# A change to a kernel

A Trainium2 kernel in Tile for eight cores. Each change is traced through the code before it is run; then its result is given, and at the end why.

## The inputs

From the reference program:

~~~python
kernel_name = 'mk_macaron_d1_jaxref_r8_cf4d0b'
~~~

The reference program's inputs, by name, type and shape, before any split over the cores:

~~~text
L0_attn_x: bfloat16 [32, 256, 128]
L0_attn_Wq: bfloat16 [128, 256]
L0_attn_Wk: bfloat16 [128, 256]
L0_attn_Wv: bfloat16 [128, 128]
L0_attn_Wo: bfloat16 [128, 128]
L0_ffn_W1: bfloat16 [128, 512]
L0_ffn_b1: bfloat16 [512]
L0_ffn_A1: bfloat16 [3, 128, 8]
L0_ffn_B1: bfloat16 [3, 8, 512]
L0_ffn_R1: bfloat16 [128, 3]
L0_ffn_W2: bfloat16 [512, 128]
L0_ffn_b2: bfloat16 [128]
L0_ffn_A2: bfloat16 [3, 512, 8]
L0_ffn_B2: bfloat16 [3, 8, 128]
L0_ffn_R2: bfloat16 [512, 3]
~~~

## The kernel

This version passes the check below.

~~~python
from contextlib import ExitStack
import concourse.bass as bass
from concourse import mybir
from concourse.libnrt import (
    PhysicalAddress,
    get_dma_mask_from_physical,
    logical_to_physical_core_id,
)
ACT = mybir.ActivationFunctionType
ALU = mybir.AluOpType
AX = mybir.AxisListType
F32 = mybir.dt.float32
BF16 = mybir.dt.bfloat16
NB = 4
EPS_LN = 1e-5
EPS_Z = 1e-12
def input_shard_spec():
    return {"L0_attn_x": (("core_a", "core_b", "hbm"), None, None)}
LAT = {"PE": 220, "ACT": 150, "DVE": 130, "POOL": 150, "SP": 0}
class Task:
    def __init__(self, gen, prio, t=0.0):
        self.gen, self.prio, self.t = gen, prio, t
        self.end = t
        self.eng = None
        self.req = None
class Flow:
    def __init__(self, slots, weight):
        self.free, self.ev, self.tasks = {}, {}, []
        self.slots, self.count, self.weight = slots, {}, weight
        self.cur = None
        self.log = []
    def add(self, gen, prio, t=0.0):
        task = Task(gen, prio, t)
        self.tasks.append(task)
    def post(self, key, extra=0.0):
        self.ev[key] = self.cur.t + extra
    def rel(self, tag, n):
        self.ev[(tag, n)] = self.cur.t
    def _next(self, task, val=None):
        self.cur = task
        try:
            task.req = task.gen.send(val)
        except StopIteration:
            self.tasks.remove(task)
    def _start(self, task):
        kind, arg = task.req
        if kind == "wait":
            return (max(task.t, self.ev[arg]), None) if arg in self.ev else None
        if kind == "get":
            n = self.count.get(arg, 0)
            if n < self.slots[arg]:
                return task.t, n
            old = (arg, n - self.slots[arg])
            return (max(task.t, self.ev[old]), n) if old in self.ev else None
        best = None
        for e, d in arg.items():
            ready = task.t - (LAT[e] - 60 if task.eng == e and e == "POOL" else 0)
            if task.eng == e == "PE":
                ready = task.t - 200
            at = max(ready, self.free.get(e, 0.0))
            if best is None or at + d < best[2]:
                best = (at, e, at + d)
        return best[0], best[1]
    def run(self):
        for task in list(self.tasks):
            self._next(task)
        while self.tasks:
            pick = None
            for task in list(self.tasks):
                while task in self.tasks and task.req[0] == "wait" and task.req[1] in self.ev:
                    t = self.ev[task.req[1]]
                    if t > task.t:
                        task.t, task.eng = t, None
                    self._next(task)
                if task not in self.tasks:
                    continue
                got = self._start(task)
                if got is None:
                    continue
                key = (got[0] + self.weight * task.prio, task.prio)
                if pick is None or key < pick[0]:
                    pick = (key, task, got)
            assert pick is not None, [t.req for t in self.tasks]
            _, task, (at, val) = pick
            kind, arg = task.req
            self.log.append((at, task.t, kind, val, arg, task.gen.__name__, task.prio))
            if kind == "get":
                self.count[arg] = val + 1
                if at > task.t:
                    task.t, task.eng = at, None
            else:
                task.end = at + arg[val]
                self.free[val] = task.end
                task.t = task.end + LAT[val]
                task.eng = val
            self._next(task, val)
def op(**durs):
    return ("op", durs)
def get(tag):
    return ("get", tag)
def wait(*key):
    return ("wait", key)
def kernel(tc, ins, outs):
    nc = tc.nc
    out = outs[0]
    x_in = ins["L0_attn_x"]
    with ExitStack() as st:
        cst = st.enter_context(tc.tile_pool(name="cst", bufs=1))
        per = st.enter_context(tc.tile_pool(name="per", bufs=1))
        apool = st.enter_context(tc.tile_pool(name="apool", bufs=8))
        psS = st.enter_context(tc.tile_pool(name="psS", bufs=2, space=bass.MemoryType.PSUM))
        psH = st.enter_context(tc.tile_pool(name="psH", bufs=2, space=bass.MemoryType.PSUM))
        psM = st.enter_context(tc.tile_pool(name="psM", bufs=1, space=bass.MemoryType.PSUM))
        psY = st.enter_context(tc.tile_pool(name="psY", bufs=1, space=bass.MemoryType.PSUM))
        def tile_S():
            return psS.tile([128, 1024], F32, name="S", tag="S")
        def tile_H():
            return psH.tile([128, 512], F32, name="H", tag="H")
        mbank = psM.tile([128, 4, 128], F32, name="mbank")
        def tile_M(i, dt):
            v = mbank[:, i % 4, :]
            return v.bitcast(BF16) if dt == BF16 else v
        flow = Flow({"S": 2, "H": 2, "M": 4, "Y": 1, "A": 8}, 150.0)
        xb = [cst.tile([128, 2, 128], BF16, name=f"xb{b}") for b in range(NB)]
        def load_x(b):
            nc.sync.dma_start(out=xb[b][:], in_=x_in[b].rearrange("(p j) d -> p j d", j=2))
        raw1 = cst.tile([128, 27], BF16, name="raw1")
        raww1 = cst.tile([128, 512], BF16, name="raww1")
        rawqk = cst.tile([128, 512], BF16, name="rawqk")
        rawv = cst.tile([128, 128], BF16, name="rawv")
        ra1 = cst.tile([128, 27], BF16, name="ra1")
        w1 = cst.tile([128, 512], BF16, name="w1")
        ra2 = cst.tile([128, 4, 27], BF16, name="ra2")
        w2 = cst.tile([128, 4, 128], BF16, name="w2")
        wqk = cst.tile([128, 512], BF16, name="wqk")
        wv = cst.tile([128, 128], BF16, name="wv")
        wo = cst.tile([128, 128], BF16, name="wo")
        b1z = cst.tile([128, 512], BF16, name="b1z")
        b2z = cst.tile([128, 128], BF16, name="b2z")
        load_x(0)
        nc.scalar.dma_start(out=raw1[:, 0:3], in_=ins["L0_ffn_R1"][:, :])
        nc.sync.dma_start(
            out=raw1[:, 3:27].rearrange("d (e r) -> d e r", e=3),
            in_=ins["L0_ffn_A1"][:, :, :].rearrange("e d r -> d e r"),
        )
        nc.scalar.dma_start(out=raww1[:], in_=ins["L0_ffn_W1"][:, :])
        nc.scalar.preload_act_table_set("natural_log_exp_and_others")
        load_x(1)
        epsl = cst.tile([128, 1], F32, name="epsl")
        nc.vector.memset(epsl[:], EPS_LN)
        idn = cst.tile([128, 128], BF16, name="idn")
        nc.gpsimd.memset(idn[:], 1.0)
        nc.gpsimd.affine_select(idn[:], idn[:], pattern=[[1, 128]], compare_op=ALU.is_equal, fill=0.0, base=0, channel_multiplier=-1)
        nc.vector.memset(b1z[:], 0.0)
        nc.vector.memset(b2z[:], 0.0)
        nc.sync.dma_start(out=b1z[0:24, :], in_=ins["L0_ffn_B1"][:, :, :].rearrange("e r h -> (e r) h"))
        nc.sync.dma_start(out=b1z[24:25, :], in_=ins["L0_ffn_b1"][:].rearrange("(o h) -> o h", o=1))
        load_x(2)
        nc.sync.dma_start(out=ra2[:, :, 0:3], in_=ins["L0_ffn_R2"][:, :].rearrange("(c p) e -> p c e", p=128))
        for e in range(3):
            nc.sync.dma_start(
                out=ra2[:, :, 3 + 8 * e : 11 + 8 * e],
                in_=ins["L0_ffn_A2"][e].rearrange("(c p) r -> p c r", p=128),
            )
        nc.sync.dma_start(out=w2[:], in_=ins["L0_ffn_W2"][:, :].rearrange("(c p) d -> p c d", p=128))
        nc.sync.dma_start(out=b2z[0:24, :], in_=ins["L0_ffn_B2"][:, :, :].rearrange("e r h -> (e r) h"))
        nc.sync.dma_start(out=b2z[24:25, :], in_=ins["L0_ffn_b2"][:].rearrange("(o h) -> o h", o=1))
        nc.sync.dma_start(out=rawqk[:, 0:256], in_=ins["L0_attn_Wq"][:, :])
        nc.sync.dma_start(out=rawqk[:, 256:512], in_=ins["L0_attn_Wk"][:, :])
        nc.sync.dma_start(out=rawv[:], in_=ins["L0_attn_Wv"][:, :])
        load_x(3)
        nc.sync.dma_start(out=wo[:], in_=ins["L0_attn_Wo"][:, :])
        NZ = 2 * NB
        zgs = cst.tile([128, NZ, 2, 128], BF16, name="zgs")
        nc.vector.memset(zgs[:, 0:2, :, 24:128], 0.0)
        cmat = cst.tile([128, 128], BF16, name="cmat")
        nc.vector.tensor_scalar(cmat[:], idn[:], -1.0 / 128.0, None, ALU.add)
        hm = cst.tile([128, 8], F32, name="hm")
        nc.gpsimd.memset(hm[:], 1.0)
        nc.gpsimd.affine_select(hm[:], hm[:], pattern=[[-16, 8]], compare_op=ALU.is_ge, fill=0.0, base=0, channel_multiplier=1)
        nc.gpsimd.affine_select(hm[:], hm[:], pattern=[[16, 8]], compare_op=ALU.is_ge, fill=0.0, base=15, channel_multiplier=-1)
        qz = [cst.tile([128, 2, 8, 256], BF16, name=f"qz{k}") for k in range(2)]
        tri = cst.tile([128, 256], BF16, name="tri")
        nc.gpsimd.memset(tri[:], 1.0)
        nc.gpsimd.affine_select(tri[:], tri[:], pattern=[[1, 256]], compare_op=ALU.is_ge, fill=0.0, base=0, channel_multiplier=-1)
        vaug = [cst.tile([128, 2, 16, 9], BF16, name=f"vaug{k}") for k in range(NB)]
        for k in range(NB):
            nc.gpsimd.memset(vaug[k][:], 1.0)
        nc.gpsimd.memset(zgs[:, 2:NZ, :, 24:128], 0.0)
        nc.gpsimd.memset(qz[1][:], 0.0)
        def mm(o, lhsT, rhs, start, stop):
            nc.tensor.matmul(o, lhsT=lhsT, rhs=rhs, start=start, stop=stop, skip_group_check=True)
        def center(n, parts):
            i = yield get("H")
            p = tile_H()
            src = parts[0][2]
            yield op(PE=n * 0.83)
            mm(p[:, 0:n], cmat[:], src, True, True)
            for dst, (a, b), _, scale in parts:
                e = yield op(ACT=60 + 0.83 * (b - a), DVE=70 + 1.04 * (b - a))
                if e == "ACT":
                    nc.scalar.activation(dst, p[:, a:b], ACT.Copy, scale=scale)
                else:
                    nc.vector.tensor_scalar(dst, p[:, a:b], scale, None, ALU.mult)
            flow.rel("H", i)
        epsname = {}
        def stats(key, src, rs, extra):
            stt = per.tile([128, 2, 6], F32, name=f"stt{key}")
            mv = per.tile([128, 2, 2], F32, name=f"mv{key}")
            ln = per.tile([128, 2], F32, name=f"ln{key}")
            for t in range(2):
                yield op(DVE=202)
                nc.vector.bn_stats(stt[:, t, :], src[:, t, :])
            yield op(DVE=150)
            for t in range(2):
                nc.vector.bn_aggr(mv[:, t, :], stt[:, t, :])
            yield op(ACT=188)
            nc.scalar.activation(ln[:], mv[:, :, 1], ACT.Ln, bias=epsl[:], scale=1.0)
            yield op(ACT=95)
            nc.scalar.activation(rs[:], ln[:], ACT.Exp, scale=-0.5)
            yield from extra(ln)
        def gates(key, g, rs, zg):
            mx = per.tile([128, 2], F32, name=f"mx{key}")
            ee = per.tile([128, 2, 3], F32, name=f"ee{key}")
            sm = per.tile([128, 2], F32, name=f"sm{key}")
            rc = per.tile([128, 2], F32, name=f"rc{key}")
            def wide(v):
                return v[:].unsqueeze(2).to_broadcast([128, 2, 3])
            yield op(DVE=71)
            nc.vector.reduce_max(mx[:], g[:, :, 0:3], axis=AX.X)
            yield op(DVE=75)
            nc.vector.tensor_tensor(ee[:], g[:, :, 0:3], wide(mx), ALU.subtract)
            yield op(DVE=75)
            nc.vector.tensor_tensor(ee[:], ee[:], wide(rs), ALU.mult)
            yield op(ACT=98)
            nc.scalar.activation(ee[:], ee[:], ACT.Exp)
            yield op(DVE=75)
            nc.vector.reduce_sum(sm[:], ee[:], axis=AX.X)
            yield op(DVE=81)
            nc.vector.reciprocal(rc[:], sm[:])
            yield op(DVE=75)
            nc.vector.tensor_tensor(ee[:], ee[:], wide(rc), ALU.mult)
            yield op(DVE=119)
            nc.vector.tensor_tensor(
                zg[:, :, 0:24].rearrange("p t (e r) -> p t e r", e=3),
                g[:, :, 3:27].rearrange("p t (e r) -> p t e r", e=3),
                ee[:].unsqueeze(3).to_broadcast([128, 2, 3, 8]),
                ALU.mult,
            )
        def transposed(key, src0, src1, perm=False):
            i = yield get("M")
            tp = tile_M(i, BF16)
            yield op(PE=140)
            nc.tensor.transpose(tp[:, 0:128], src0, idn[:])
            nc.tensor.transpose(tp[:, 128:256], src1, idn[:])
            o = per.tile([128, 256], BF16, name=f"tr{key}")
            e = yield op(DVE=198, ACT=264)
            if e == "ACT":
                nc.scalar.copy(o[:], tp)
            else:
                nc.vector.tensor_copy(o[:], tp)
            flow.rel("M", i)
            return o
        def relu(h, c2, hp):
            e = yield op(ACT=478, DVE=598)
            o = h[:, 2 * c2 : 2 * c2 + 2, :].rearrange("p a b -> p (a b)")
            if e == "ACT":
                nc.scalar.activation(o, hp, ACT.Relu)
            else:
                nc.vector.tensor_scalar(o, hp, 0.0, None, ALU.max)
        def ffn(key, n, src, dst, done, wide):
            rs = per.tile([128, 2], F32, name=f"rs{key}")
            hr = per.tile([128, 2], F32, name=f"hr{key}")
            zg = zgs[:, n]
            def extra(ln):
                yield op(ACT=95)
                nc.scalar.activation(zg[:, :, 24], ln[:], ACT.Exp, scale=0.5)
                flow.post((key, "rs"))
                yield op(POOL=150)
                nc.gpsimd.tensor_scalar(hr[:], rs[:], 0.5, None, ALU.mult)
                flow.post((key, "hr"))
            flow.add(stats(key, src, rs, extra), flow.cur.prio + 0.1, flow.cur.t)
            flow._next(flow.tasks[-1])
            flow.cur = None
            yield ("wait", "start")
            xT = yield from transposed(key, src[:, 0, :], src[:, 1, :])
            i = yield get("M")
            g = tile_M(i, F32)[:, 0:64].rearrange("p (t c) -> p t c", c=32)
            yield op(PE=50)
            for t in range(2):
                mm(g[:, t, 0:27], xT[:, 128 * t : 128 * t + 128], ra1[:], True, True)
            def base(hp, c2, off):
                for k in range(2):
                    c = 2 * c2 + k
                    mm(hp[:, off + 256 * k : off + 256 * k + 256], w1[:, 128 * c : 128 * c + 128], xT[:], k == 0, False)
            def lora(hp, c2, off):
                for k in range(2):
                    c = 2 * c2 + k
                    mm(hp[:, off + 256 * k : off + 256 * k + 256], b1z[:, 128 * c : 128 * c + 128], zt[:], False, k == 1)
            if wide == "S":
                i0 = yield get("S")
                hp = tile_S()
                yield op(PE=300)
                base(hp, 0, 0)
                yield op(PE=300)
                base(hp, 1, 512)
                flow.cur.t -= 600
            yield ("wait", (key, "rs"))
            yield from gates(key + "a", g, rs, zg)
            flow.rel("M", i)
            zt = yield from transposed(key + "z", zg[:, 0, :], zg[:, 1, :])
            h = per.tile([128, 4, 256], BF16, name=f"h{key}")
            if wide == "H":
                i0 = yield get("H")
                hp = tile_H()
                yield op(PE=300)
                base(hp, 0, 0)
            yield op(PE=300)
            lora(hp, 0, 0)
            pe_t = flow.cur.t
            yield from relu(h, 0, hp[:, 0:512])
            if wide == "H":
                flow.rel("H", i0)
            t_relu0 = flow.cur.t
            flow.cur.t, flow.cur.eng = pe_t, "PE"
            if wide == "H":
                i1 = yield get("H")
                hp = tile_H()
                yield op(PE=600)
                base(hp, 1, 0)
                lora(hp, 1, 0)
                yield from relu(h, 1, hp[:, 0:512])
                flow.rel("H", i1)
            else:
                yield op(PE=300)
                lora(hp, 1, 512)
                yield from relu(h, 1, hp[:, 512:1024])
                flow.rel("S", i0)
            flow.cur.t = max(flow.cur.t, t_relu0)
            i = yield get("M")
            g = tile_M(i, F32)[:, 0:64].rearrange("p (t c) -> p t c", c=32)
            yield op(PE=200)
            for t in range(2):
                for c in range(4):
                    mm(g[:, t, 0:27], h[:, c, 128 * t : 128 * t + 128], ra2[:, c, :], c == 0, c == 3)
            def outbase(o):
                for t in range(2):
                    for c in range(4):
                        mm(o[:, t, :], h[:, c, 128 * t : 128 * t + 128], w2[:, c, :], c == 0 and t == 0, False)
            if wide == "S":
                i2 = yield get("H")
                o = tile_H()[:, 0:256].rearrange("p (t c) -> p t c", c=128)
                yield op(PE=512)
                outbase(o)
                flow.cur.t -= 512
            yield from gates(key + "b", g, rs, zg)
            flow.rel("M", i)
            zt = yield from transposed(key + "y", zg[:, 0, :], zg[:, 1, :])
            if wide == "H":
                i2 = yield get("H")
                o = tile_H()[:, 0:256].rearrange("p (t c) -> p t c", c=128)
                yield op(PE=512)
                outbase(o)
            yield op(PE=128)
            for t in range(2):
                mm(o[:, t, :], zt[:, 128 * t : 128 * t + 128], b2z[:], False, t == 1)
            yield ("wait", (key, "hr"))
            yield op(DVE=420)
            for t in range(2):
                nc.vector.scalar_tensor_tensor(dst[:, t, :], o[:, t, :], hr[:, t : t + 1], src[:, t, :], ALU.mult, ALU.add)
            flow.rel("H", i2)
            flow.post(done)
        kTs = {}
        def copy_any(dst, src, n):
            e = yield op(ACT=60 + 0.83 * n, DVE=70 + 1.04 * n)
            if e == "ACT":
                nc.scalar.copy(dst, src)
            else:
                nc.vector.tensor_copy(dst, src)
        def apre(b, src):
            key = f"A{b}"
            rs = per.tile([128, 2], F32, name=f"rs{key}")
            def none(ln):
                return
                yield
            yield from stats(key, src, rs, none)
            dg = per.tile([128, 2, 128], BF16, name=f"dg{key}")
            yield op(DVE=220)
            for t in range(2):
                nc.vector.tensor_scalar(dg[:, t, :], idn[:], rs[:, t : t + 1], None, ALU.mult)
            i = yield get("H")
            tp = tile_H()
            yield op(PE=140)
            for t in range(2):
                mm(tp[:, 128 * t : 128 * t + 128], src[:, t, :], dg[:, t, :], True, True)
            xT = per.tile([128, 256], BF16, name=f"xT{key}")
            yield from copy_any(
                xT[:].rearrange("d (p j) -> d j p", j=2), tp[:, 0:256].rearrange("d (j p) -> d j p", j=2), 256
            )
            flow.rel("H", i)
            i = yield get("H")
            qp = tile_H()
            yield op(PE=256)
            for hf in range(2):
                mm(qp[:, 256 * hf : 256 * hf + 256], wqk[:, 128 * hf : 128 * hf + 128], xT[:], True, True)
            t_x = flow.cur.t
            qT = per.tile([128, 2, 256], BF16, name=f"qT{key}")
            yield from copy_any(qT[:].rearrange("p a b -> p (a b)"), qp[:, 0:512], 512)
            flow.rel("H", i)
            t_q = flow.cur.t
            z = qz[b % 2]
            def fill():
                if b >= 2:
                    yield wait("Sdone", b - 2)
                if b == 0:
                    for hf in range(2):
                        for h2 in range(4):
                            yield op(DVE=260)
                            for h in (2 * h2, 2 * h2 + 1):
                                nc.vector.tensor_scalar(z[:, hf, h, :], qT[:, hf, :], hm[:, h : h + 1], None, ALU.mult)
                            flow.post(("q", b, hf, h2 // 2))
                else:
                    for h in range(8):
                        yield op(SP=550)
                        nc.sync.dma_start(out=z[16 * h : 16 * h + 16, :, h, :], in_=qT[16 * h : 16 * h + 16, :, :])
                    for hf in range(2):
                        for h2 in range(2):
                            flow.post(("q", b, hf, h2), 2000)
            me = flow.cur
            flow.add(fill(), me.prio, t_q)
            flow._next(flow.tasks[-1])
            flow.cur = me
            me.t, me.eng = t_x, None
            i = yield get("H")
            kp = tile_H()
            yield op(PE=256)
            for hf in range(2):
                mm(kp[:, 256 * hf : 256 * hf + 256], wqk[:, 256 + 128 * hf : 384 + 128 * hf], xT[:], True, True)
            kT = per.tile([128, 2, 256], BF16, name=f"kT{key}")
            yield from copy_any(kT[:].rearrange("p a b -> p (a b)"), kp[:, 0:512], 512)
            kTs[b] = kT
            flow.rel("H", i)
            flow.post(("k", b))
            i = yield get("H")
            vp = tile_H()
            yield op(PE=128)
            for kb in range(2):
                mm(vp[:, 128 * kb : 128 * kb + 128], xT[:, 128 * kb : 128 * kb + 128], wv[:], True, True)
            yield from copy_any(
                vaug[b][:, :, :, 0:8].rearrange("p k h e -> p (k h) e"),
                vp[:, 0:256].rearrange("p (kh e) -> p kh e", e=8),
                256,
            )
            flow.rel("H", i)
            flow.post(("v", b))
        TILES = ((0, 0, 0), (0, 0, 1), (1, 0, 0), (0, 1, 0), (0, 1, 1), (1, 1, 0))
        As = {}
        def squares(b):
            yield wait("k", b)
            kT, z = kTs[b], qz[b % 2]
            for n, (kb, hf, g4) in enumerate(TILES):
                yield wait("q", b, hf, g4 if kb == 0 else 1)
                i = yield get("S")
                S = tile_S()
                yield op(PE=530)
                for s in range(2):
                    o = S[:, 512 * s : 512 * s + 512]
                    if kb == 0:
                        h0 = 4 * g4 + 2 * s
                        mm(o, kT[:, hf, 0:128], z[:, hf, h0 : h0 + 2, :], True, True)
                    else:
                        mm(o, kT[:, hf, 128:256], z[:, hf, 4 * s : 4 * s + 4, 128:256], True, True)
                t_pe = flow.cur.t
                if n == 5:
                    flow.post(("Sdone", b))
                me = flow.cur
                flow.add(square(b, n, S, i), me.prio, t_pe)
                flow._next(flow.tasks[-1])
                flow.cur = me
                me.eng = "PE"
        def square(b, n, S, i):
            kb, hf, g4 = TILES[n]
            ia = yield get("A")
            A = apool.tile([128, 1024], BF16, name="A")
            yield op(ACT=904)
            nc.scalar.activation(A[:], S[:], ACT.Square, scale=0.25, bias=1.0)
            flow.rel("S", i)
            nh = 8 if kb else 4
            yield op(POOL=1033 if kb else 579)
            dg = A[:].rearrange("p (h c) -> p h c", h=nh)[:, :, 0:128]
            nc.gpsimd.affine_select(dg, dg, pattern=[[0, nh], [1, 128]], compare_op=ALU.is_ge, fill=0.0, base=0, channel_multiplier=-1)
            As[b, n] = (A, ia)
            flow.post(("A", b, n))
        def finish(b, x1b, x2b):
            key = f"Y{b}"
            va = vaug[b]
            vf = va[:].rearrange("p k h e -> p k (h e)")
            yield wait("v", b)
            yield wait("A", b, 0)
            iy = yield get("Y")
            yp = psY.tile([128, 512], F32, name="yp", tag="yp")
            y = yp[:, 0:288].rearrange("p (t c) -> p t c", c=144)
            yield op(PE=220)
            mm(y[:, 0, :], tri[:, 0:128], vf[:, 0, :], True, False)
            mm(y[:, 1, :], tri[:, 128:256], vf[:, 0, :], False, False)
            mm(y[:, 1, :], tri[:, 0:128], vf[:, 1, :], False, False)
            for n, (kb, hf, g4) in enumerate(TILES):
                yield wait("A", b, n)
                A, ia = As[b, n]
                yield op(PE=200)
                for i in range(8 if kb else 4):
                    hd = 8 * hf + 4 * g4 + i
                    if kb == 0:
                        for t in range(2):
                            mm(y[:, t, 9 * hd : 9 * hd + 9], A[:, 256 * i + 128 * t : 256 * i + 128 * t + 128], va[:, 0, hd, :], False, False)
                    else:
                        mm(y[:, 1, 9 * hd : 9 * hd + 9], A[:, 128 * i : 128 * i + 128], va[:, 1, hd, :], False, n == 5 and i == 7)
                flow.rel("A", ia)
            flow.post(("AVdone", b))
            y4 = y.rearrange("p t (h e) -> p t h e", e=9)
            rd = per.tile([128, 2, 16], F32, name=f"rd{key}")
            yn = per.tile([128, 2, 128], BF16, name=f"yn{key}")
            yield op(DVE=98)
            nc.vector.tensor_scalar(rd[:], y4[:, :, :, 8], 2.0 * EPS_Z, None, ALU.add)
            yield op(DVE=269)
            nc.vector.reciprocal(rd[:], rd[:])
            yield op(DVE=335)
            nc.vector.tensor_tensor(
                yn[:].rearrange("p t (h e) -> p (t h) e", e=8),
                yp[:, 0:288].rearrange("p (th e) -> p th e", e=9)[:, :, 0:8],
                rd[:].rearrange("p t h -> p (t h)").unsqueeze(2).to_broadcast([128, 32, 8]),
                ALU.mult,
            )
            flow.rel("Y", iy)
            yT = yield from transposed(key, yn[:, 0, :], yn[:, 1, :])
            i = yield get("H")
            o = tile_H()
            yv = yT[:].rearrange("f (p j) -> f j p", j=2)
            yield op(PE=128)
            for j in range(2):
                mm(o[:, 128 * j : 128 * j + 128], yv[:, j, :], wo[:], True, True)
            yield op(DVE=331)
            nc.vector.tensor_tensor(
                x2b[:].rearrange("p t c -> p (t c)"), o[:, 0:256], x1b[:].rearrange("p t c -> p (t c)"), ALU.add
            )
            flow.rel("H", i)
            flow.post(("x2", b))
        x1 = [per.tile([128, 2, 128], BF16, name=f"x1_{b}") for b in range(NB)]
        x2 = [per.tile([128, 2, 128], BF16, name=f"x2_{b}") for b in range(NB)]
        xo = [per.tile([128, 2, 128], BF16, name=f"xo_{b}") for b in range(NB)]
        recv = per.tile([128, NB, 8, 2, 128], BF16, name="recv")
        outv = out.rearrange("(r b) (p j) d -> p r b j d", r=8, j=2)
        with tc.collective(replica_groups=[list(range(8))], shared_outs=[recv[:]], sems=NB) as cc:
            state = {"first": True}
            def ship(b):
                for arm in tc.SwitchCoreId([mybir.EngineType.Pool, mybir.EngineType.SP], n=128):
                    rank = arm.logical % 8
                    p0 = logical_to_physical_core_id(arm.logical - rank, 0)
                    dst = PhysicalAddress.from_phys(p0)
                    if rank == 0:
                        if state["first"]:
                            cc.wait_entry_barrier(synchronizes=[recv[:]])
                        inc = 0
                        for r in range(1, 8):
                            src = logical_to_physical_core_id(arm.logical + r, 0)
                            inc += bin(get_dma_mask_from_physical(src, p0)).count("1")
                        cc.wait_inc(cc.sems[b], inc, acquire=[recv[:, b]])
                        nc.sync.dma_start(out=outv[:, 0, b], in_=xo[b][:])
                        nc.sync.dma_start(out=outv[:, 1:8, b], in_=recv[:, b, 1:8])
                    else:
                        cc.remote_dma(
                            recv[:, b, rank],
                            xo[b][:],
                            remote_sem=cc.sems[b],
                            pid=dst.pnc,
                            routing_id=dst.rid,
                            dma_engine_mask=get_dma_mask_from_physical(int(arm), p0),
                        )
                state["first"] = False
            def first(b):
                yield from ffn(f"F{b}", b, xb[b], x1[b], ("x1", b), "S" if b < 2 else "H")
            def second(b):
                yield wait("x1", b)
                yield from apre(b, x1[b])
            def third(b):
                yield wait("x2", b)
                yield from ffn(f"G{b}", NB + b, x2[b], xo[b], ("xo", b), "S" if b >= 2 else "H")
            def send(b):
                yield wait("xo", b)
                yield wait("A", NB - 1, 5)
                yield op(POOL=600)
                ship(b)
            flow.ev["start"] = 0.0
            flow.add(center(27, ((ra1[:, 0:3], (0, 3), raw1[:], 1.0), (ra1[:, 3:27], (3, 27), raw1[:], 0.125))), -3, 2700)
            flow.add(center(512, ((w1[:], (0, 512), raww1[:], 1.0),)), -2, 3200)
            for b in range(NB):
                flow.add(first(b), b, (2050, 3200, 4700, 8500)[b])
            flow.add(center(512, ((wqk[:], (0, 512), rawqk[:], 1.0),)), -1, 7500)
            flow.add(center(128, ((wv[:], (0, 128), rawv[:], 1.0),)), -1, 7600)
            def scale2():
                yield op(POOL=200)
                nc.gpsimd.tensor_scalar(ra2[:, :, 3:27], ra2[:, :, 3:27], 0.125, None, ALU.mult)
            flow.add(scale2(), -1, 6000)
            for b in range(NB):
                flow.add(second(b), b)
                flow.add(squares(b), b + 0.5)
                flow.add(finish(b, x1[b], x2[b]), b + 0.4)
                flow.add(third(b), 5 + b)
                flow.add(send(b), 20 + b)
            flow.run()
~~~

## The check

Each version is built for the chip and then run in the instruction-level simulator with its race detector on. The run must end, and the outputs must be finite and agree with the reference within bounds. A version can fail by a data race, a semaphore race, a deadlock, NaN or inf, wrong values, a read of memory that it has not written, or a refusal by the build. The simulator fills memory that was never written with NaN and refuses most reads of bytes that still belong to an earlier tile. Tile gives a tile its slot at its first write; tiles of one tag take their slots in the order in which the code first writes them, while other ready work may be reordered; a deadlock over slots is found when the kernel is built.

## Change 1, to the kernel above

~~~diff
--- before.py
+++ after.py
@@ -16,6 +16,14 @@
 EPS_Z = 1e-12
 def input_shard_spec():
     return {"L0_attn_x": (("core_a", "core_b", "hbm"), None, None)}
+TICK = 3413.0
+PRIO = {
+    "first": (0.0, 1.0, 2.0, 3.0),
+    "second": (0.0, 0.9, 1.9, 2.9),
+    "squares": (1.3, 2.3, 3.3, 4.3),
+    "finish": (1.2, 2.2, 3.2, 4.2),
+    "third": (4.0, 5.0, 6.0, 7.0),
+}
 LAT = {"PE": 220, "ACT": 150, "DVE": 130, "POOL": 150, "SP": 0}
 class Task:
     def __init__(self, gen, prio, t=0.0):
@@ -29,6 +37,7 @@
         self.slots, self.count, self.weight = slots, {}, weight
         self.cur = None
         self.log = []
+        self.ticks = {}
     def add(self, gen, prio, t=0.0):
         task = Task(gen, prio, t)
         self.tasks.append(task)
@@ -54,6 +63,8 @@
             return (max(task.t, self.ev[old]), n) if old in self.ev else None
         best = None
         for e, d in arg.items():
+            if e == "PE":
+                d = self.pe(d, max(task.t, self.free.get(e, 0.0)))
             ready = task.t - (LAT[e] - 60 if task.eng == e and e == "POOL" else 0)
             if task.eng == e == "PE":
                 ready = task.t - 200
@@ -61,6 +72,9 @@
             if best is None or at + d < best[2]:
                 best = (at, e, at + d)
         return best[0], best[1]
+    def pe(self, d, at):
+        warm = self.ticks.get(int(at // TICK) - 1, 0) >= 3060
+        return max(d[0] * (0.513 if warm else 0.833), 25.0 * d[1])
     def run(self):
         for task in list(self.tasks):
             self._next(task)
@@ -89,7 +103,12 @@
                 if at > task.t:
                     task.t, task.eng = at, None
             else:
-                task.end = at + arg[val]
+                d = arg[val]
+                if val == "PE":
+                    k = int(at // TICK)
+                    self.ticks[k] = self.ticks.get(k, 0) + d[0]
+                    d = self.pe(d, at)
+                task.end = at + d
                 self.free[val] = task.end
                 task.t = task.end + LAT[val]
                 task.eng = val
@@ -190,11 +209,11 @@
         nc.gpsimd.memset(qz[1][:], 0.0)
         def mm(o, lhsT, rhs, start, stop):
             nc.tensor.matmul(o, lhsT=lhsT, rhs=rhs, start=start, stop=stop, skip_group_check=True)
-        def center(n, parts):
+        def center(name, n, parts):
             i = yield get("H")
             p = tile_H()
             src = parts[0][2]
-            yield op(PE=n * 0.83)
+            yield op(PE=(n, 1))
             mm(p[:, 0:n], cmat[:], src, True, True)
             for dst, (a, b), _, scale in parts:
                 e = yield op(ACT=60 + 0.83 * (b - a), DVE=70 + 1.04 * (b - a))
@@ -203,6 +222,7 @@
                 else:
                     nc.vector.tensor_scalar(dst, p[:, a:b], scale, None, ALU.mult)
             flow.rel("H", i)
+            flow.post((name,))
         epsname = {}
         def stats(key, src, rs, extra):
             stt = per.tile([128, 2, 6], F32, name=f"stt{key}")
@@ -250,7 +270,7 @@
         def transposed(key, src0, src1, perm=False):
             i = yield get("M")
             tp = tile_M(i, BF16)
-            yield op(PE=140)
+            yield op(PE=(256, 2))
             nc.tensor.transpose(tp[:, 0:128], src0, idn[:])
             nc.tensor.transpose(tp[:, 128:256], src1, idn[:])
             o = per.tile([128, 256], BF16, name=f"tr{key}")
@@ -284,9 +304,10 @@
             flow.cur = None
             yield ("wait", "start")
             xT = yield from transposed(key, src[:, 0, :], src[:, 1, :])
+            yield wait("ra1")
             i = yield get("M")
             g = tile_M(i, F32)[:, 0:64].rearrange("p (t c) -> p t c", c=32)
-            yield op(PE=50)
+            yield op(PE=(54, 2))
             for t in range(2):
                 mm(g[:, t, 0:27], xT[:, 128 * t : 128 * t + 128], ra1[:], True, True)
             def base(hp, c2, off):
@@ -297,12 +318,13 @@
                 for k in range(2):
                     c = 2 * c2 + k
                     mm(hp[:, off + 256 * k : off + 256 * k + 256], b1z[:, 128 * c : 128 * c + 128], zt[:], False, k == 1)
+            yield wait("w1")
             if wide == "S":
                 i0 = yield get("S")
                 hp = tile_S()
-                yield op(PE=300)
+                yield op(PE=(512, 2))
                 base(hp, 0, 0)
-                yield op(PE=300)
+                yield op(PE=(512, 2))
                 base(hp, 1, 512)
                 flow.cur.t -= 600
             yield ("wait", (key, "rs"))
@@ -313,9 +335,9 @@
             if wide == "H":
                 i0 = yield get("H")
                 hp = tile_H()
-                yield op(PE=300)
+                yield op(PE=(512, 2))
                 base(hp, 0, 0)
-            yield op(PE=300)
+            yield op(PE=(512, 2))
             lora(hp, 0, 0)
             pe_t = flow.cur.t
             yield from relu(h, 0, hp[:, 0:512])
@@ -326,20 +348,21 @@
             if wide == "H":
                 i1 = yield get("H")
                 hp = tile_H()
-                yield op(PE=600)
+                yield op(PE=(1024, 4))
                 base(hp, 1, 0)
                 lora(hp, 1, 0)
                 yield from relu(h, 1, hp[:, 0:512])
                 flow.rel("H", i1)
             else:
-                yield op(PE=300)
+                yield op(PE=(512, 2))
                 lora(hp, 1, 512)
                 yield from relu(h, 1, hp[:, 512:1024])
                 flow.rel("S", i0)
             flow.cur.t = max(flow.cur.t, t_relu0)
+            yield wait("ra2")
             i = yield get("M")
             g = tile_M(i, F32)[:, 0:64].rearrange("p (t c) -> p t c", c=32)
-            yield op(PE=200)
+            yield op(PE=(216, 8))
             for t in range(2):
                 for c in range(4):
                     mm(g[:, t, 0:27], h[:, c, 128 * t : 128 * t + 128], ra2[:, c, :], c == 0, c == 3)
@@ -350,7 +373,7 @@
             if wide == "S":
                 i2 = yield get("H")
                 o = tile_H()[:, 0:256].rearrange("p (t c) -> p t c", c=128)
-                yield op(PE=512)
+                yield op(PE=(1024, 8))
                 outbase(o)
                 flow.cur.t -= 512
             yield from gates(key + "b", g, rs, zg)
@@ -359,9 +382,9 @@
             if wide == "H":
                 i2 = yield get("H")
                 o = tile_H()[:, 0:256].rearrange("p (t c) -> p t c", c=128)
-                yield op(PE=512)
+                yield op(PE=(1024, 8))
                 outbase(o)
-            yield op(PE=128)
+            yield op(PE=(256, 2))
             for t in range(2):
                 mm(o[:, t, :], zt[:, 128 * t : 128 * t + 128], b2z[:], False, t == 1)
             yield ("wait", (key, "hr"))
@@ -390,7 +413,7 @@
                 nc.vector.tensor_scalar(dg[:, t, :], idn[:], rs[:, t : t + 1], None, ALU.mult)
             i = yield get("H")
             tp = tile_H()
-            yield op(PE=140)
+            yield op(PE=(256, 2))
             for t in range(2):
                 mm(tp[:, 128 * t : 128 * t + 128], src[:, t, :], dg[:, t, :], True, True)
             xT = per.tile([128, 256], BF16, name=f"xT{key}")
@@ -398,9 +421,10 @@
                 xT[:].rearrange("d (p j) -> d j p", j=2), tp[:, 0:256].rearrange("d (j p) -> d j p", j=2), 256
             )
             flow.rel("H", i)
+            yield wait("wqk")
             i = yield get("H")
             qp = tile_H()
-            yield op(PE=256)
+            yield op(PE=(512, 2))
             for hf in range(2):
                 mm(qp[:, 256 * hf : 256 * hf + 256], wqk[:, 128 * hf : 128 * hf + 128], xT[:], True, True)
             t_x = flow.cur.t
@@ -433,7 +457,7 @@
             me.t, me.eng = t_x, None
             i = yield get("H")
             kp = tile_H()
-            yield op(PE=256)
+            yield op(PE=(512, 2))
             for hf in range(2):
                 mm(kp[:, 256 * hf : 256 * hf + 256], wqk[:, 256 + 128 * hf : 384 + 128 * hf], xT[:], True, True)
             kT = per.tile([128, 2, 256], BF16, name=f"kT{key}")
@@ -441,9 +465,10 @@
             kTs[b] = kT
             flow.rel("H", i)
             flow.post(("k", b))
+            yield wait("wv")
             i = yield get("H")
             vp = tile_H()
-            yield op(PE=128)
+            yield op(PE=(256, 2))
             for kb in range(2):
                 mm(vp[:, 128 * kb : 128 * kb + 128], xT[:, 128 * kb : 128 * kb + 128], wv[:], True, True)
             yield from copy_any(
@@ -462,7 +487,7 @@
                 yield wait("q", b, hf, g4 if kb == 0 else 1)
                 i = yield get("S")
                 S = tile_S()
-                yield op(PE=530)
+                yield op(PE=(1024, 2))
                 for s in range(2):
                     o = S[:, 512 * s : 512 * s + 512]
                     if kb == 0:
@@ -500,14 +525,14 @@
             iy = yield get("Y")
             yp = psY.tile([128, 512], F32, name="yp", tag="yp")
             y = yp[:, 0:288].rearrange("p (t c) -> p t c", c=144)
-            yield op(PE=220)
+            yield op(PE=(432, 3))
             mm(y[:, 0, :], tri[:, 0:128], vf[:, 0, :], True, False)
             mm(y[:, 1, :], tri[:, 128:256], vf[:, 0, :], False, False)
             mm(y[:, 1, :], tri[:, 0:128], vf[:, 1, :], False, False)
             for n, (kb, hf, g4) in enumerate(TILES):
                 yield wait("A", b, n)
                 A, ia = As[b, n]
-                yield op(PE=200)
+                yield op(PE=(72, 8))
                 for i in range(8 if kb else 4):
                     hd = 8 * hf + 4 * g4 + i
                     if kb == 0:
@@ -536,7 +561,7 @@
             i = yield get("H")
             o = tile_H()
             yv = yT[:].rearrange("f (p j) -> f j p", j=2)
-            yield op(PE=128)
+            yield op(PE=(256, 2))
             for j in range(2):
                 mm(o[:, 128 * j : 128 * j + 128], yv[:, j, :], wo[:], True, True)
             yield op(DVE=331)
@@ -591,20 +616,21 @@
                 yield op(POOL=600)
                 ship(b)
             flow.ev["start"] = 0.0
-            flow.add(center(27, ((ra1[:, 0:3], (0, 3), raw1[:], 1.0), (ra1[:, 3:27], (3, 27), raw1[:], 0.125))), -3, 2700)
-            flow.add(center(512, ((w1[:], (0, 512), raww1[:], 1.0),)), -2, 3200)
+            def scale2():
+                yield op(DVE=160)
+                nc.vector.tensor_scalar(ra2[:, :, 3:27], ra2[:, :, 3:27], 0.125, None, ALU.mult)
+                flow.post(("ra2",))
+            flow.free.update(ACT=2750.0, POOL=7300.0, DVE=650.0)
+            flow.add(center("ra1", 27, ((ra1[:, 0:3], (0, 3), raw1[:], 1.0), (ra1[:, 3:27], (3, 27), raw1[:], 0.125))), -3, 3200)
+            flow.add(center("w1", 512, ((w1[:], (0, 512), raww1[:], 1.0),)), -2, 4300)
+            flow.add(scale2(), -1, 7000)
+            flow.add(center("wqk", 512, ((wqk[:], (0, 512), rawqk[:], 1.0),)), -1, 8900)
+            flow.add(center("wv", 128, ((wv[:], (0, 128), rawv[:], 1.0),)), -1, 9300)
             for b in range(NB):
-                flow.add(first(b), b, (2050, 3200, 4700, 8500)[b])
-            flow.add(center(512, ((wqk[:], (0, 512), rawqk[:], 1.0),)), -1, 7500)
-            flow.add(center(128, ((wv[:], (0, 128), rawv[:], 1.0),)), -1, 7600)
-            def scale2():
-                yield op(POOL=200)
-                nc.gpsimd.tensor_scalar(ra2[:, :, 3:27], ra2[:, :, 3:27], 0.125, None, ALU.mult)
-            flow.add(scale2(), -1, 6000)
-            for b in range(NB):
-                flow.add(second(b), b)
-                flow.add(squares(b), b + 0.5)
-                flow.add(finish(b, x1[b], x2[b]), b + 0.4)
-                flow.add(third(b), 5 + b)
+                flow.add(first(b), PRIO["first"][b], (2300, 4300, 5200, 9500)[b])
+                flow.add(second(b), PRIO["second"][b])
+                flow.add(squares(b), PRIO["squares"][b])
+                flow.add(finish(b, x1[b], x2[b]), PRIO["finish"][b])
+                flow.add(third(b), PRIO["third"][b])
                 flow.add(send(b), 20 + b)
             flow.run()
~~~

### Trace

**1. Hunks, in order.**
- `TICK`, `PRIO`: host constants for the planner.
- `Flow.ticks`, `Flow.pe`: PE cost becomes a pair (columns, matmuls), both in `_start` and in `run`.
- `center(name, ...)`: posts `(name,)` at the end.
- Each `op(PE=...)` becomes a tuple.
- New waits: `ra1`, `w1`, `ra2` in `ffn`; `wqk`, `wv` in `apre`.
- `scale2` moves from Pool to DVE and posts `("ra2",)`.
- `flow.free.update(...)`, new start times, new priorities.

No tile shape, pool, tag, semaphore, remote transfer or matmul operand changes. Besides the engine of `scale2`, what can change is the order in which instructions are emitted and the engine of each `op` that offers both ACT and DVE. PSUM stays at 4 (S) + 2 (H) + 1 (M) + 1 (Y) = 8 banks.

**2. Is any PE cost still a number?** `self.pe(d, ...)` indexes `d[0]` and `d[1]`, so a leftover scalar would raise an error. The sites are center, transposed, both gate projections, base (S twice, H once), lora (H/S shared, the 1024 pair, S second), both outbase, the b2z product, apre's four, squares, finish's three. The hunks cover every one. The other dictionaries have no PE key. `run` charges `d[0]` to `ticks` and then computes the duration; both are numeric. Closed.

**3. Do the event keys match?** `wait("w1")` is `("wait", ("w1",))`; `flow.post((name,))` stores `("w1",)`. The names passed are ra1, w1, wqk, wv, and `scale2` posts `("ra2",)`. Each is posted once, so every new wait can be met. The old `("wait", "start")` still matches `flow.ev["start"]`.

**4. Are the prepared weights written before their first read is emitted?** A matmul emitted before the centering copy would read unwritten SBUF. `ra1` is read after `yield wait("ra1")`. `w1` is read in `base`, after its wait, for both widths. `ra2` is read after its wait, so scaled. `wqk` is waited for before qp, and kp comes later in the same generator; `wv` before vp. `w2`, `wo`, `b1z` and `b2z` come from DMAs and memsets emitted before the planner starts. This order no longer rests on timing.

**5. Is the moved `scale2` legal?** `nc.vector.tensor_scalar(ra2[:, :, 3:27], ra2[:, :, 3:27], 0.125, ...)` is bf16 SBUF to SBUF, with identical input and output patterns, on 128 partitions. The Trainium skill's VectorE page warns of partial overlap in two-port modes; here each half is written where it was read. The DMAs that fill `ra2` are emitted earlier, and Tile orders them.

**6. Can the planner emit a square's matmul before its `z` heads are written?** This is the sharpest place. For b = 0, `flow.post(("q", b, hf, h2 // 2))` fires at h2 = 0, when only heads 0 and 1 exist, and again at h2 = 1. Tile 0 reads heads 0–3. `qz[0]` has no memset, so an early emission would read unwritten memory.

Let the h2 = 0 op end on DVE at T. The event carries T+130. The next fill op is ready at T+130 with priority 0.0, so its key is T+130 if DVE is free. The square's PE op has key at least T+130 + 150·1.3 = T+325. Fill goes first unless another DVE op slips into the 130 ns gap. A competitor has `at` ≥ T; with priority 0.9 or more its key is at least T+135, above T+130. That covers second(1), the remaining ffn tasks and their stats.

Left are tasks of lower priority number: F0, which is complete; the centers and `scale2`, which sit near 9 µs or before, while x1_0 is needed first; and apre(0) itself. If its `kT` copy takes DVE, squares must wait for `("k", 0)`, later than the delayed fill. Its `vaug` copy follows k by a PE op plus latency, about 433 cold, whereas the square's key is about k + 213 + 195 = k + 408, with fill already ahead by then. The same arithmetic holds for h2 = 2 to 3 and for hf = 1. The old margin was 75; it is now 195.

**7. `qz` reuse.** For b = 1 and above, events are posted only after all eight DMAs are emitted. `qz[1]` is cleared by Pool beforehand; `qz[0]` keeps b = 0's masked zeros off the diagonal. b = 2 waits for `("Sdone", 0)`, posted when tile 5's matmuls have been emitted. Tile supplies the write-after-read order.

**8. Can real slots deadlock?** `get` number n needs the release of number n − slots, and `rel` follows the last emitted use. Thus when H number n is first written, only n − 1 can also be live, whichever of the two is written first. The same holds for S (2), A (8) and Y (1). Emission order therefore always fits the slots.

**9. Can the planner stall (`assert pick is not None`)?** The new waits come while little is held: `w1` is awaited with an M slot held, but center needs only H, PE and a copy; `ra2` is awaited after S or H is released; `wqk` and `wv` are awaited with no H held.

The remaining cycle: an S-wide ffn holds H number k and wants M number n, while another holds M number n − 4 and wants H number k + 2. Rough times: F0 takes its output H near 10.4 µs and wants M near 12.0; F1's second M get is near 11.1 and wants an H behind F0. A cycle needs three M gets in between; F3's first two come before 11.1 and F2's later one near 12.5. F0's M is then about the next one, whose predecessor four back is released. G2 and G3 have the same form with fewer rivals. Not proved for every time, but not seen.

S holders never wait for H. A square waiting for A depends on finish of an earlier batch, which needs no S and releases A before its own M and H.

**10. Accumulation in shared banks.** `mbank` puts four views in one bank, where any start clears bits. Each accumulating group over c = 0..3 is emitted inside one op, so no other M matmul falls inside it in code order; TensorE work on the same bank keeps queue order by Tile's tracker. Base and lora are far apart, but H and S banks belong to one tile, and `k == 0` starts the bank once. Unchanged in structure.

**11. The collective.** `send` still waits for `("xo", b)` and `("A", 3, 5)`; each batch has its own `cc.sems[b]`, the first ship emitted takes the barrier, and all cores share one host plan. Rank 0's waits depend on transfers that need nothing from rank 0 after entry.

**12. Weighing.** No certain fault appears. The most likely failure would be a planner stall over H and M, at build. The riskiest access is the first square's read of `z` heads 2 and 3; `"squares": (1.3, ...)` against `"second": (0.0, 0.9, ...)` closes it. The forecast is that the version passes.

Verdict before the run: it passes the check (chance of passing: 86 in 100).

### Result

The version passed the check.

## Why change 1 passed

A near version read memory that it had not written, or went out of bounds:

~~~text
concourse.bass_interp.WorkerFailure: Worker process crashed during simulation: 1 (exit code 1), 2 (exit code 1), 3 (exit code 1), 4 (exit code 1), 5 (exit code 1), 6 (exit code 1), 8 (exit code 1)
Worker 1 raised RuntimeError: Attempt to read data for sbuf tensor w1_125 (id: 15) accessed memory that's uninitialized
(The other workers' errors are in this exception's `raised`, and on stderr.)
~~~

From that version to this one (the hunks that bear on the fault; 4 others are left out):

~~~diff
--- before.py
+++ after.py
@@ -210,5 +210,5 @@
         def mm(o, lhsT, rhs, start, stop):
             nc.tensor.matmul(o, lhsT=lhsT, rhs=rhs, start=start, stop=stop, skip_group_check=True)
-        def center(n, parts):
+        def center(name, n, parts):
             i = yield get("H")
             p = tile_H()
@@ -223,4 +223,5 @@
                     nc.vector.tensor_scalar(dst, p[:, a:b], scale, None, ALU.mult)
             flow.rel("H", i)
+            flow.post((name,))
         epsname = {}
         def stats(key, src, rs, extra):
@@ -317,4 +319,5 @@
                     c = 2 * c2 + k
                     mm(hp[:, off + 256 * k : off + 256 * k + 256], b1z[:, 128 * c : 128 * c + 128], zt[:], False, k == 1)
+            yield wait("w1")
             if wide == "S":
                 i0 = yield get("S")
@@ -614,10 +620,11 @@
                 yield op(DVE=160)
                 nc.vector.tensor_scalar(ra2[:, :, 3:27], ra2[:, :, 3:27], 0.125, None, ALU.mult)
+                flow.post(("ra2",))
             flow.free.update(ACT=2750.0, POOL=7300.0, DVE=650.0)
-            flow.add(center(27, ((ra1[:, 0:3], (0, 3), raw1[:], 1.0), (ra1[:, 3:27], (3, 27), raw1[:], 0.125))), -3, 3200)
-            flow.add(center(512, ((w1[:], (0, 512), raww1[:], 1.0),)), -2, 4300)
+            flow.add(center("ra1", 27, ((ra1[:, 0:3], (0, 3), raw1[:], 1.0), (ra1[:, 3:27], (3, 27), raw1[:], 0.125))), -3, 3200)
+            flow.add(center("w1", 512, ((w1[:], (0, 512), raww1[:], 1.0),)), -2, 4300)
             flow.add(scale2(), -1, 7000)
-            flow.add(center(512, ((wqk[:], (0, 512), rawqk[:], 1.0),)), -1, 8900)
-            flow.add(center(128, ((wv[:], (0, 128), rawv[:], 1.0),)), -1, 9300)
+            flow.add(center("wqk", 512, ((wqk[:], (0, 512), rawqk[:], 1.0),)), -1, 8900)
+            flow.add(center("wv", 128, ((wv[:], (0, 128), rawv[:], 1.0),)), -1, 9300)
             for b in range(NB):
                 flow.add(first(b), PRIO["first"][b], (2300, 4300, 5200, 9500)[b])
~~~

The version passes. The place most easily broken is the read of `w1` in `base`. The host planner decides the order in which instructions are emitted, and the code orders a read after a write only if the write is emitted first. `yield wait("w1")` stands before either width's `base`, and `_start` returns nothing for a wait until its key is in `ev`. `flow.post((name,))` adds that key only after `center` has emitted its matmul and the copy into `w1`. So the copy always precedes the read in the emitted order, whatever the modelled times are.

The near version has the same start times (F0 at 2300, the `w1` center at 4300) but neither the post nor the wait. Its message says the SBUF tensor `w1_125` was read while uninitialized; the likely reader is F0's `base` (the instruction is not named). The added lines force exactly that order, and likewise for `ra1`, `ra2`, `wqk` and `wv`, whose failures no run shows.

In the earlier passing kernel no line enforced this order; the start time 3200 and priority -2 of the `w1` center made it come out right. The rule comes from the code and the near version's message, not from a skill page.

On a chip. No chip run of this version is shown, and a pass in the simulator leaves that open.

The trace in hindsight. The forecast was right. Step 4 decided it: it named the danger of a matmul emitted before the centering copy and closed it with the waits, which is the fault that the near version shows. Step 9 is incomplete where it speaks of "the remaining cycle", as if the one over H and M were the only one: an S-wide `ffn` also holds its projection's M slot while it gets S, and holds S while it gets M for `zt`. The margins in step 6 recount correctly: 150·1.3 = 195 now, 150·0.5 = 75 before, and 0.9·150 = 135 against 130. Step 6's placing of the centers "near 9 µs or before" and step 9's times, such as "near 10.4 µs", were estimates, not derived. The pass settles that this plan does not stall. Step 12 ranked the read of `z` as riskiest; the near version's run points to `w1`.

To carry over. When a change alters the cost model, start times or priorities of a planner that chooses emission order, check that every read of a prepared buffer waits for an event posted after the emitted write, or that the write is emitted before the planner starts or earlier in the same generator, rather than relying on modelled times.
